# A change to a kernel

A Trainium2 kernel in raw Bass. Each change is traced through the code before it is run; then its result is given, and at the end why.

## The inputs

From the reference program:

~~~python
kernel_name = 'mk_adaln_d1_jaxref_r8_ef8d47'
~~~

The reference program's inputs, by name, type and shape:

~~~text
L0_attn_x: float32 [16, 256, 128]
L0_attn_inW_f: float32 [512, 128]
L0_attn_convW_f: float32 [256, 1, 4]
L0_attn_convB_f: float32 [256]
L0_attn_xpW_f: float32 [40, 256]
L0_attn_dtW_f: float32 [256, 8]
L0_attn_dtB_f: float32 [256]
L0_attn_Alog_f: float32 [256, 16]
L0_attn_Dp_f: float32 [256]
L0_attn_outW_f: float32 [128, 256]
L0_attn_inW_b: float32 [512, 128]
L0_attn_convW_b: float32 [256, 1, 4]
L0_attn_convB_b: float32 [256]
L0_attn_xpW_b: float32 [40, 256]
L0_attn_dtW_b: float32 [256, 8]
L0_attn_dtB_b: float32 [256]
L0_attn_Alog_b: float32 [256, 16]
L0_attn_Dp_b: float32 [256]
L0_attn_outW_b: float32 [128, 256]
L0_ffn_router_w: float32 [8, 128]
L0_ffn_w1: float32 [8, 128, 256]
L0_ffn_w2: float32 [8, 256, 128]
L0_c: float32 [16, 128]
L0_wmod: float32 [128, 768]
~~~

## The kernel

This version passes the check below. Parts that the changes do not touch are left out, as marked.

~~~python
import concourse.bass as bass
from concourse import mybir
from contextlib import ExitStack
F32 = mybir.dt.float32
BF16 = mybir.dt.bfloat16
U32 = mybir.dt.uint32
ALU = mybir.AluOpType
ACT = mybir.ActivationFunctionType
P = 128
BATCH, SEQ, DM = 16, 256, 128
DI, NS, DTR, TAPS = 256, 16, 8, 4
ND = DI // P
NE, FH = 8, 256
KF = FH // P
CB = 2
CT = CB * SEQ
NCH = BATCH // CB
TT = CT // P
W = ND * CT
PAD = SEQ + 1
WP = ND * CB * PAD
NSTEP = 2 * NS
RING = 4
AHEAD = 3
LEAD = 2
GB = 4
EPS = 1e-5
NORM = 2 * TT + 6
FIELDS = [("ident", P), ("sel32", 32), ("iota8", NE),
          ("inw", 2 * 2 * DI), ("xpw", 2 * ND * P), ("dtw", 2 * DI), ("convw", 2 * ND * TAPS), ("convb", 2 * ND),
          ("dtb", 2 * ND), ("alog", 2 * ND * NS), ("dp", 2 * ND), ("rw", NE),
          ("outw", 2 * ND * DM), ("w1", NE * FH), ("w2", NE * KF * DM)]
AT, NW = {}, 0
for _name, _n in FIELDS:
    AT[_name] = (NW, NW + _n)
    NW += _n
EARLY = AT["rw"][1]
STAGE_USES = ["xiB0", "xiB1", "zB0", "out", "attT", "zB1", "ln2T", "xdB", "router", "dtB0", "ffn0", "dtB1", "ffn1",
              "ffn2", "ffn3", "ln1T", "xiF0", "xiF1", "ffn4", "zF0", "ffn5", "zF1", "ffn6", "ffn7",
              "xdF", "dtF0", "dtF1"]
AFTER = [u for u in STAGE_USES if u in ("out", "attT", "ln2T", "router") or u.startswith("ffn")]
BEFORE_B = ["xiB0", "xiB1", "zB0", "zB1", "xdB", "dtB0", "dtB1"]
BEFORE_F = ["ln1T", "xiF0", "xiF1", "zF0", "zF1", "xdF", "dtF0", "dtF1"]
def build(nc, x_l, modpack, wpack, out_l):
    ctx = ExitStack()
    with ctx:
        def sb(name, shape, dt=F32):
            return ctx.enter_context(nc.sbuf_tensor(name, shape, dt))
        def pb(name, shape=(P, CT), dt=F32):
            return ctx.enter_context(nc.psum_tensor(name, list(shape), dt))
        def sem(name):
            return ctx.enter_context(nc.semaphore(name))
        wt = sb("wt", [P, NW])
        def field(name):
            return wt[:, AT[name][0]:AT[name][1]]
# ... lines 56 to 86 left out
        xc = sb("xc", [P, ND, CT])
# ... lines 88 to 92 left out
        sp_e = sb("sp_e", [P, ND, CT])
        sp_l = sb("sp_l", [P, ND, CT])
        sp_r = sb("sp_r", [P, ND, CT])
        delta = sb("delta", [P, 2, ND, CT])
        du = sb("du", [P, 2, ND, CT])
# ... lines 98 to 134 left out
        def seqs(buf, r):
            return buf[:, r, :].rearrange("p (k b t) -> p k b t", k=ND, b=CB)[:, :, :, 0:SEQ]
# ... lines 137 to 147 left out
        dt_full, dt_act, expln_s, corr_done, delta_s = (sem("dt_full"), sem("dt_act"), sem("expln_s"),
                                                        sem("corr_done"), sem("delta_s"))
# ... lines 150 to 187 left out
        def wait_stage(pe, use, i, uses, before):
            k = uses.index(use)
            s, v = stage_reader(uses[k - 1], i) if k else before
            pe.wait_ge(s, v)
        block = ctx.enter_context(nc.Block())
        @block.sync
        def _(sp):
            def load_x_in(c):
                sp.dma_start(x_in[:].rearrange("p s d -> p (s d)"), x_l[c]).then_inc(x_in_loaded, 16)
            def load_x_res(c):
                sp.dma_start(x_res[:].rearrange("p s d -> p (s d)"), x_l[c]).then_inc(x_res_loaded, 16)
            def store(c):
                sp.wait_ge(out_s, 2 * (c + 1))
                sp.dma_start(out_l[c], out_t[:].rearrange("p s d -> p (s d)")).then_inc(stored, 16)
            sp.dma_start(state[:, 0, 0:BATCH + 6 * DM], modpack).then_inc(modpack_loaded, 16)
            load_x_in(0)
            sp.dma_start(wt[:, 0:EARLY], wpack[:, 0:EARLY]).then_inc(w_early, 16)
            sp.dma_start(wt[:, EARLY:NW], wpack[:, EARLY:NW]).then_inc(w_late, 16)
            sp.wait_ge(xn_done, TT)
            load_x_in(1)
            load_x_res(0)
            with sp.Fori(1, NCH - 1) as i:
                sp.wait_ge(xn_done, TT * (i + 1))
                load_x_in(i + 1)
                sp.wait_ge(x1_done, i)
                load_x_res(i)
                store(i - 1)
            sp.wait_ge(x1_done, NCH - 1)
            load_x_res(NCH - 1)
            store(NCH - 2)
            store(NCH - 1)
            sp.wait_ge(stored, 16 * NCH)
        @block.tensor
        def _(pe):
            def transpose_tiles(dst, src):
                for s in range(TT):
                    last = nc.tensor.transpose(dst[:, s * P:(s + 1) * P], src[:, s * P:(s + 1) * P], ident)
                return last
            def ln1T(c):
                pe.wait_ge(xn_done, TT * (c + 1))
                transpose_tiles(stage, xn[:].rearrange("p s d -> p (s d)")).then_inc(ln1_full, 1)
            def xi(q, d, k, c):
                pe.wait_ge(hT_done, CB * (c + 1))
                nc.tensor.matmul(stage[:], inw[:, d, k * P:(k + 1) * P], hT[:], start=True, stop=True).then_inc(xi_full, 1)
            def zz(q, d, k):
                nc.tensor.matmul(stage[:], inw[:, d, DI + k * P:DI + (k + 1) * P], hT[:],
                                 start=True, stop=True).then_inc(z_full, 1)
            def xd(q, d):
                pe.wait_ge(silu_s, 2 * q + 2)
                for k in range(ND):
                    last = nc.tensor.matmul(stage[:], xpw[:, d, k, :], u[:, d, k, :], start=(k == 0), stop=(k == ND - 1))
                last.then_inc(xd_full, 1)
            def dt(q, d, k):
                pe.wait_ge(cast_s, 2 * q + 2)
                nc.tensor.matmul(stage[:], dtw[32:32 + DTR, d, k * P:(k + 1) * P], dt_in[32:32 + DTR, :],
                                 start=True, stop=True).then_inc(dt_full, 1)
            def bcast_b(t, q, d, n, first=False):
                if n == 0:
                    pe.wait_ge(split_s, q + 1)
                if not first:
                    pe.wait_ge(b_copied, t)
                nc.tensor.matmul(ps_b[:], selector[:, n, :], parts[:, d, :], start=True, stop=True).then_inc(b_full, 1)
            def bcast_c(t, q, d, n, first=False):
                if not first:
                    pe.wait_ge(hc_done, t - 1)
                nc.tensor.matmul(ps_c[n % 2][:], selector[:, NS + n, :], parts[:, d, :],
                                 start=True, stop=True).then_inc(c_full, 1)
            def nsum(t, q, n, first=False):
                pe.wait_ge(hc_done, t + 1)
                if n == 0 and not first:
# ... lines 258 to 261 left out
            def outproj(c):
                pe.wait_ge(y2_done, 2 * (c + 1))
                for j in range(2 * ND):
                    d, k = j // ND, j % ND
                    last = nc.tensor.matmul(stage[:], outw[:, d, k, :], y2[:, d, k, :], start=(j == 0), stop=(j == 2 * ND - 1))
                last.then_inc(out_full, 1)
            def attT(c):
                pe.wait_ge(att_done, CB * (c + 1))
                transpose_tiles(stage, att).then_inc(attT_full, 1)
            def ln2T(c):
                pe.wait_ge(xn2_done, TT * (c + 1))
                transpose_tiles(stage, xn2[:].rearrange("p s d -> p (s d)")).then_inc(ln2_full, 1)
            def router(c):
                pe.wait_ge(h2T_done, CB * (c + 1))
                for s in range(TT):
                    last = nc.tensor.matmul(stage[:, s * NE:(s + 1) * NE], h2T[:, s * P:(s + 1) * P], rw,
                                            start=True, stop=True)
                last.then_inc(router_full, 1)
            def hidden0(c, e, first=False):
                if not first:
                    pe.wait_ge(hidden_copied, 2 * NE * c + 2 * e - 1)
                nc.tensor.matmul(ps_h[:], w1[:, e, 0:P], h2T[:], start=True, stop=True).then_inc(h_full, 1)
            def hidden1(c, e):
                nc.tensor.matmul(stage[:], w1[:, e, P:2 * P], h2T[:], start=True, stop=True).then_inc(h_full, 1)
            def expert_out(c, e, first=False):
                pe.wait_ge(gelu_done, NE * c + e + 1)
                if not first:
# ... lines 289 to 293 left out
                last.then_inc(o_full, 1)
            def side(use, i, uses, before):
                wait_stage(pe, use, i, uses, before)
                c = i - 1
# ... lines 298 to 309 left out
                else:
                    back = "B" in use
                    d, q, cc = (1, 2 * i + 1, i) if back else (0, 2 * i + 2, i + 1)
                    k = int(use[-1]) if use[-1].isdigit() else 0
                    if use.startswith("xi"):
                        xi(q, d, k, cc)
                    elif use.startswith("z"):
                        zz(q, d, k)
                    elif use.startswith("xd"):
                        xd(q, d)
                    else:
                        dt(q, d, k)
            PE_SIDE = {0: ["xiB0"], 1: ["xiB1"], 2: ["zB0"], 3: ["out"], 4: ["attT", "zB1"], 7: ["ln2T"],
                       8: ["xdB", "router"], 9: ["dtB0", "ffn0"], 10: ["dtB1", "ffn1"], 11: ["ffn2"], 12: ["ffn3"],
                       15: ["ln1T", "eo0"], 16: ["xiF0", "eo1"], 17: ["xiF1", "ffn4", "eo2"],
                       18: ["zF0", "ffn5", "eo3"], 19: ["zF1", "ffn6"], 20: ["ffn7"], 21: ["xdF"], 22: ["dtF0"],
                       23: ["dtF1"], 25: ["eo4"], 26: ["eo5"], 27: ["eo6"], 28: ["eo7"]}
            def iteration(i, uses, before, first=False, last=False):
                q0 = 2 * i
                if first:
                    for s in range(AHEAD):
                        bcast_b(s, 0, 0, s, first=(s == 0))
                    bcast_c(0, 0, 0, 0, first=True)
                for s in range(NSTEP):
                    d, n = s // NS, s % NS
                    t = NSTEP * i + s
                    more = not (last and s == NSTEP - 1)
                    d1, n1 = ((s + 1) // NS) % 2, (s + 1) % NS
                    q1 = q0 + (s + 1) // NS
                    if not (last and s + AHEAD >= NSTEP):
                        bcast_b(t + AHEAD, q0 + (s + AHEAD) // NS, ((s + AHEAD) // NS) % 2, (s + AHEAD) % NS)
                    for use in PE_SIDE.get(s, []):
                        if use.startswith("eo"):
                            if "ffn0" in uses:
                                e = int(use[2:])
                                expert_out(i - 1, e, first=(e == 0 and isinstance(i, int) and i == 1))
                        elif use in uses:
                            if use.startswith("ffn"):
                                e = int(use[3:])
                                hidden0(i - 1, e, first=(e == 0 and isinstance(i, int) and i == 1))
                            side(use, i, uses, before)
                    if more:
                        bcast_c(t + 1, q1, d1, n1, first=(first and s == 0))
                    if s > 0:
                        nsum(t - 1, q0 + (s - 1) // NS, (s - 1) % NS, first=(first and s == 1))
                    elif not first:
                        nsum(t - 1, q0 - 1, NS - 1)
# ... lines 357 to 393 left out
        def _(act):
            def xn1(c):
                act.wait_ge(ln1_s, NORM * (c + 1))
                for s in range(TT):
                    nc.scalar.activation(xn[:, s, :], x_in[:, s, :], ACT.Identity, scale=rstd[:, s:s + 1],
                                         bias=shift[:, s:s + 1]).then_inc(xn_done, 1)
            def modulate1(c):
                act.wait_ge(ln1_full, c + 1)
                for b in range(CB):
                    nc.scalar.activation(hT[:, b * SEQ:(b + 1) * SEQ], stage[:, b * SEQ:(b + 1) * SEQ], ACT.Identity,
                                         scale=mods[:, 1, bass.ds(CB * c + b, 1)],
                                         bias=mods[:, 0, bass.ds(CB * c + b, 1)]).then_inc(hT_done, 1)
            def xpad_copy(q, d, k):
                act.wait_ge(xi_full, ND * q + k + 1)
                at = (TAPS - 1) if d == 0 else 0
                nc.scalar.copy(xpad[:, d, k, :, at:at + SEQ],
                               stage[:].rearrange("p (b t) -> p b t", b=CB)).then_inc(xpad_done, 1)
            def tap0(q, d, k, first=False):
                act.wait_ge(xpad_done, ND * q + k + 1)
                if k == 0 and not first:
                    act.wait_ge(delta_s, 4 * (q - 1) + 1)
                at = 0 if d == 0 else TAPS - 1
                nc.scalar.activation(xc[:, k, :].rearrange("p (b t) -> p b t", b=CB), xpad[:, d, k, :, at:at + SEQ],
                                     ACT.Identity, scale=convw[:, d, k, 0:1], bias=convb[:, d, k:k + 1]
                                     ).then_inc(tap0_done, 1)
            def z_copy(q, d, k, first=False):
                act.wait_ge(z_full, ND * q + k + 1)
                if not first:
                    act.wait_ge(y2_done, q - 1)
                nc.scalar.copy(sz[:, d, k, :], stage[:]).then_inc(z_copied, 1)
            def silus(q, d):
                act.wait_ge(z_copied, ND * (q + 1))
                nc.scalar.activation(sz[:, d], sz[:, d], ACT.Silu).then_inc(silu_s, 1)
                act.wait_ge(conv_s, ND * (TAPS - 1) * (q + 1))
                nc.scalar.activation(u[:, d], xc[:], ACT.Silu).then_inc(silu_s, 1)
            def casts(q, d):
                act.wait_ge(xd_full, q + 1)
                nc.scalar.copy(dt_in[32:32 + DTR, :], stage[32:32 + DTR, :]).then_inc(cast_s, 1)
                nc.scalar.copy(parts[:, d, :], stage[:]).then_inc(cast_s, 1)
            def dt_acts(q, d, k, first=False):
                act.wait_ge(dt_full, ND * q + k + 1)
                if k == 0 and not first:
                    act.wait_ge(delta_s, 4 * (q - 1) + 3)
                nc.scalar.activation(sp_e[:, k, :], stage[:], ACT.Abs, bias=dtb[:, d, k:k + 1]).then_inc(dt_act, 1)
                nc.scalar.activation(sp_r[:, k, :], stage[:], ACT.Relu, bias=dtb[:, d, k:k + 1]).then_inc(dt_act, 1)
            def exp_ln(q):
                act.wait_ge(dt_act, 2 * ND * (q + 1))
                nc.scalar.activation(sp_e[:], sp_e[:], ACT.Exp, scale=-1.0).then_inc(expln_s, 1)
                act.wait_ge(expln_s, 2 * q + 1)
                nc.scalar.activation(sp_l[:], sp_e[:], ACT.Ln, bias=1.0).then_inc(expln_s, 1)
            def step(t, q, d, n, head):
                r = n % RING
                act.wait_ge(b_full, t + 1)
                if head >= RING:
                    act.wait_ge(drive_done, t - RING + 1)
                nc.scalar.copy(b_sb[:, r, :], ps_b[:]).then_inc(b_copied, 1)
                if n == 0:
                    act.wait_ge(delta_s, 4 * q + 3)
                if head >= RING:
                    act.wait_ge(scan_done, t - RING + 1)
                else:
                    act.wait_ge(zeroed, 1)
                for k in range(ND):
                    nc.scalar.activation(seqs(decay, r)[:, k], delta[:, d, k, :].rearrange("p (b t) -> p b t", b=CB),
                                         ACT.Exp, scale=amat[:, d, k, n:n + 1]).then_inc(decay_done, 1)
            def att_scale(c):
                act.wait_ge(out_full, c + 1)
                for b in range(CB):
                    nc.scalar.activation(att[:, b * SEQ:(b + 1) * SEQ], stage[:, b * SEQ:(b + 1) * SEQ], ACT.Identity,
                                         scale=mods[:, 2, bass.ds(CB * c + b, 1)]).then_inc(att_done, 1)
            def xn2_(c):
                act.wait_ge(ln2_s, NORM * (c + 1))
                for s in range(TT):
                    nc.scalar.activation(xn2[:, s, :], x1[:, s, :], ACT.Identity, scale=rstd2[:, s:s + 1],
                                         bias=shift2[:, s:s + 1]).then_inc(xn2_done, 1)
            def modulate2(c):
                act.wait_ge(ln2_full, c + 1)
                for b in range(CB):
                    nc.scalar.activation(h2T[:, b * SEQ:(b + 1) * SEQ], stage[:, b * SEQ:(b + 1) * SEQ], ACT.Identity,
                                         scale=mods[:, 4, bass.ds(CB * c + b, 1)],
                                         bias=mods[:, 3, bass.ds(CB * c + b, 1)]).then_inc(h2T_done, 1)
            def gate_exp(c):
                act.wait_ge(gap_done, c + 1)
                nc.scalar.activation(gap_e[:], gap[:], ACT.Exp).then_inc(gap_exp, 1)
            def hidden_copy(c, e, head=False):
                for k in range(KF):
                    act.wait_ge(h_full, 2 * NE * c + 2 * e + k + 1)
                    if k == 0 and not head:
                        act.wait_ge(o_full, NE * c + e - GB + 1)
                    nc.scalar.copy(g[:, e % GB, k, :], (ps_h if k == 0 else stage)[:]).then_inc(hidden_copied, 1)
            def gelus(c, e0):
                act.wait_ge(hidden_copied, 2 * NE * c + 2 * (e0 + GB))
                for e in range(e0, e0 + GB):
                    nc.scalar.activation(g[:, e % GB], g[:, e % GB], ACT.Gelu).then_inc(gelu_done, 1)
            def side(s, i, after=True, before=True, first=False, second=False):
                c = i - 1
                qb, qf = 2 * i + 1, 2 * i + 2
                if s == 0:
                    xpad_copy(qb, 1, 0)
                elif s == 1:
                    xpad_copy(qb, 1, 1)
                    tap0(qb, 1, 0)
                elif s == 2:
                    tap0(qb, 1, 1)
                    z_copy(qb, 1, 0, first)
                elif s == 3 and after:
                    att_scale(c)
                elif s == 4:
                    z_copy(qb, 1, 1, first)
                elif s == 6 and after:
                    xn2_(c)
                elif s == 7:
                    if after:
                        modulate2(c)
                    silus(qb, 1)
                elif s == 8:
                    casts(qb, 1)
                elif s == 9:
                    dt_acts(qb, 1, 0)
                    if after:
                        gate_exp(c)
                        hidden_copy(c, 0, second)
                elif s == 10:
                    dt_acts(qb, 1, 1)
                    if after:
                        hidden_copy(c, 1, second)
                elif s == 11 and after:
                    hidden_copy(c, 2, second)
                elif s == 12:
                    if after:
                        hidden_copy(c, 3, second)
                    exp_ln(qb)
                    if after:
                        gelus(c, 0)
                elif s == 14 and before:
                    xn1(i + 1)
                elif s == 15 and before:
                    modulate1(i + 1)
                elif s == 16 and before:
                    xpad_copy(qf, 0, 0)
                elif s == 17:
                    if before:
                        xpad_copy(qf, 0, 1)
                        tap0(qf, 0, 0)
                    if after:
                        hidden_copy(c, 4)
                elif s == 18:
                    if before:
                        tap0(qf, 0, 1)
                        z_copy(qf, 0, 0)
                    if after:
                        hidden_copy(c, 5)
                elif s == 19:
                    if before:
                        z_copy(qf, 0, 1)
                    if after:
                        hidden_copy(c, 6)
                elif s == 20:
                    if after:
                        hidden_copy(c, 7)
                    if before:
                        silus(qf, 0)
                elif s == 21 and before:
                    casts(qf, 0)
                elif s == 22 and before:
                    dt_acts(qf, 0, 0)
                elif s == 23 and before:
                    dt_acts(qf, 0, 1)
                elif s == 24:
                    if before:
                        exp_ln(qf)
                    if after:
                        gelus(c, 4)
            def iteration(i, first=False, **kw):
                for s in range(NSTEP):
                    step(NSTEP * i + s, 2 * i + s // NS, s // NS, s % NS, s if first else RING)
                    side(s - LEAD, i, first=first, **kw)
            act.wait_ge(modpack_loaded, 16)
            nc.scalar.activation(silu_c[:], ct, ACT.Silu).then_inc(silu_c_done, 1)
            act.wait_ge(w_early, 16)
            act.wait_ge(mod_full, 1)
            nc.scalar.copy(mods[:].rearrange("p j b -> p (j b)"), stage[:, 0:6 * BATCH]).then_inc(mods_s, 1)
            for r in range(BATCH // 4):
                act.wait_ge(gb_full, r + 1)
                nc.scalar.copy(gb_rows[:, 4 * r:4 * r + 4, :].rearrange("p b d -> p (b d)"), ps_h[:]).then_inc(gb_s, 1)
# ... lines 579 to 610 left out
        def _(dve):
            def norm_stats(src, st, m, v, s_, hold, c):
# ... lines 613 to 618 left out
                dve.wait_ge(s_, NORM * c + 2 * TT)
                nc.vector.tensor_scalar(v[:], m[:, :, 1], EPS, None, ALU.add).then_inc(s_, 1)
            def norm_root(m, v, rs, tmp, sh, s_, seed_done, c):
                n0 = NORM * c + 2 * TT + 1
                dve.wait_ge(seed_done, c + 1)
                nc.vector.tensor_tensor(tmp[:], rs[:], rs[:], ALU.mult).then_inc(s_, 1)
                dve.wait_ge(s_, n0 + 1)
                nc.vector.tensor_tensor(tmp[:], tmp[:], v[:], ALU.mult).then_inc(s_, 1)
                dve.wait_ge(s_, n0 + 2)
                nc.vector.tensor_scalar(tmp[:], tmp[:], -0.5, 1.5, ALU.mult, ALU.add).then_inc(s_, 1)
                dve.wait_ge(s_, n0 + 3)
                nc.vector.tensor_tensor(rs[:], rs[:], tmp[:], ALU.mult).then_inc(s_, 1)
                dve.wait_ge(s_, n0 + 4)
                nc.vector.scalar_tensor_tensor(out=sh[:], in0=m[:, :, 0], scalar=-1.0, in1=rs[:], op0=ALU.mult,
                                               op1=ALU.mult).then_inc(s_, 1)
            def ln1(c, first=False):
                dve.wait_ge(x_in_loaded, 16 * (c + 1))
                if not first:
                    dve.wait_ge(xn_done, TT * c)
                norm_stats(x_in, stats, mv, var, ln1_s, 0, c)
            def ln1_root(c):
                norm_root(mv, var, rstd, newton, shift, ln1_s, seed1, c)
            def taps(q, d, k):
                v = xc[:, k, :].rearrange("p (b t) -> p b t", b=CB)
                for j in range(1, TAPS):
                    if j == 1:
                        dve.wait_ge(tap0_done, ND * q + k + 1)
                    else:
                        dve.wait_ge(conv_s, (TAPS - 1) * (ND * q + k) + j - 1)
                    at = j if d == 0 else TAPS - 1 - j
                    nc.vector.scalar_tensor_tensor(out=v, in0=xpad[:, d, k, :, at:at + SEQ],
                                                   scalar=convw[:, d, k, j:j + 1], in1=v, op0=ALU.mult,
                                                   op1=ALU.add).then_inc(conv_s, 1)
            def residue(q, d):
                dve.wait_ge(cast_s, 2 * (q + 1))
                nc.vector.tensor_tensor(rest[64:128, :], stage[64:128, :], parts[64:128, d, :],
                                        ALU.subtract).then_inc(rest_done, 1)
                dve.wait_ge(rest_done, q + 1)
                nc.vector.tensor_copy(parts[64:128, d, :], rest[64:128, :]).then_inc(mid_done, 1)
                dve.wait_ge(mid_done, q + 1)
                nc.vector.tensor_tensor(parts[96:128, d, :], rest[96:128, :], parts[96:128, d, :],
                                        ALU.subtract).then_inc(split_s, 1)
            def correction(q):
                dve.wait_ge(expln_s, 2 * q + 1)
                nc.vector.tensor_scalar(xc[:], sp_e[:], 1.0, -1.0, ALU.add, ALU.add).then_inc(corr_done, 1)
# ... lines 664 to 680 left out
            def residual(c):
                dve.wait_ge(attT_full, c + 1)
                dve.wait_ge(x_res_loaded, 16 * (c + 1))
                if not (isinstance(c, int) and c == 0):
                    dve.wait_ge(out_s, 2 * c)
                nc.vector.tensor_tensor(x1[:].rearrange("p s d -> p (s d)"), stage[:],
                                        x_res[:].rearrange("p s d -> p (s d)"), ALU.add).then_inc(x1_done, 1)
            def ln2(c):
                dve.wait_ge(x1_done, c + 1)
                norm_stats(x1, stats2, mv2, var2, ln2_s, 1, c)
            def ln2_root(c):
                norm_root(mv2, var2, rstd2, newton2, shift2, ln2_s, seed2, c)
            def route_a(c):
                dve.wait_ge(router_full, c + 1)
                nc.vector.tensor_copy(logits[:].rearrange("p s e -> p (s e)"), stage[:, 0:TT * NE]).then_inc(logits_done, 1)
                dve.wait_ge(logits_done, c + 1)
                nc.vector.memset(held[0:1, 2:3], 0.0)
                n0 = 2 * TT + 7
                for s in range(TT):
                    nc.vector.max(top[:, s, :], logits[:, s, :]).then_inc(route_s, 1)
                dve.wait_ge(route_s, n0 * c + TT)
                nc.vector.memset(held[0:1, 3:4], 0.0)
                for s in range(TT):
                    nc.vector.max_index(top_i[:, s, :], top[:, s, :], logits[:, s, :]).then_inc(route_s, 1)
                nc.vector.tensor_tensor(gap[:], top[:, :, 1:2], top[:, :, 0:1], ALU.subtract).then_inc(gap_done, 1)
                dve.wait_ge(route_s, n0 * c + 2 * TT)
                nc.vector.tensor_copy(top_f[:], top_i[:, :, 0:2]).then_inc(route_s, 1)
            def route_b(c):
                n0 = 2 * TT + 7
                k0 = n0 * c + 2 * TT + 1
                dve.wait_ge(gap_exp, c + 1)
                nc.vector.tensor_scalar(gate[:, :, 0:1], gap_e[:], 1.0, None, ALU.add).then_inc(route_s, 1)
                dve.wait_ge(route_s, k0 + 1)
                nc.vector.reciprocal(gate[:, :, 1:2], gate[:, :, 0:1]).then_inc(route_s, 1)
                dve.wait_ge(route_s, k0 + 2)
                nc.vector.tensor_tensor(gate[:, :, 2:3], gate[:, :, 1:2], gap_e[:], ALU.mult).then_inc(route_s, 1)
                for j in range(2):
                    nc.vector.tensor_tensor(pick[:, j], iota8.unsqueeze(1).to_broadcast([P, TT, NE]),
                                            top_f[:, :, j:j + 1].to_broadcast([P, TT, NE]), ALU.is_equal).then_inc(route_s, 1)
                dve.wait_ge(route_s, k0 + 5)
                nc.vector.tensor_tensor(pick[:].rearrange("p j s e -> p s j e"), pick[:].rearrange("p j s e -> p s j e"),
                                        gate[:, :, 1:3].unsqueeze(3).to_broadcast([P, TT, 2, NE]),
                                        ALU.mult).then_inc(route_s, 1)
                dve.wait_ge(route_s, k0 + 6)
                nc.vector.tensor_tensor(wexp[:], pick[:, 0], pick[:, 1], ALU.add).then_inc(wexp_done, 1)
            def combine(c, e):
                dve.wait_ge(o_full, NE * c + e + 1)
                if e == 0:
                    dve.wait_ge(wexp_done, c + 1)
                    if not (isinstance(c, int) and c == 0):
                        dve.wait_ge(out_s, 2 * c)
                else:
                    dve.wait_ge(comb_s, NE * TT * c + TT * e)
                for s in range(TT):
                    src = ps_o[:, s * DM:(s + 1) * DM]
                    if e == 0:
                        nc.vector.tensor_scalar(acc[:, s, :], src, wexp[:, s, 0:1], None, ALU.mult).then_inc(comb_s, 1)
                    else:
                        nc.vector.scalar_tensor_tensor(out=acc[:, s, :], in0=src, scalar=wexp[:, s, e:e + 1],
                                                       in1=acc[:, s, :], op0=ALU.mult, op1=ALU.add).then_inc(comb_s, 1)
            def side(s, i, after=True, before=True, first=False):
                c = i - 1
                qb, qf = 2 * i + 1, 2 * i + 2
                if s == 1 and after:
                    y_out_b(c)
                elif s == 2:
                    taps(qb, 1, 0)
                elif s == 3:
                    taps(qb, 1, 1)
                elif s == 4 and after:
                    residual(c)
                    ln2(c)
                elif s == 5 and after:
                    ln2_root(c)
                elif s == 8:
                    residue(qb, 1)
                    if after:
                        route_a(c)
                elif s == 10 and after:
                    route_b(c)
                elif s == 12 and before:
                    ln1(i + 1)
                elif s == 13:
                    correction(qb)
                    if before:
                        ln1_root(i + 1)
                elif s == 17:
                    y_out_f(i)
                elif s == 18 and before:
                    taps(qf, 0, 0)
                elif s == 19 and before:
                    taps(qf, 0, 1)
                elif s == 21 and before:
                    residue(qf, 0)
                elif s == 25 and before:
                    correction(qf)
                e = {15: 0, 16: 1, 17: 2, 18: 3, 25: 4, 26: 5, 27: 6, 28: 7}.get(s)
                if e is not None and after:
                    combine(c, e)
            def y_out_b(c):
                y_pass(2 * c + 1, 1, c)
            def y_out_f(c):
                y_pass(2 * c, 0, c)
            def y_pass(q, d, c):
                dve.wait_ge(summed, NS * (q + 1))
                if not (isinstance(c, int) and c == 0):
                    dve.wait_ge(out_full, c)
                for k in range(ND):
                    nc.vector.scalar_tensor_tensor(out=y2[:, d, k, :], in0=u[:, d, k, :], scalar=dp[:, d, k:k + 1],
                                                   in1=ps_y[k][:], op0=ALU.mult, op1=ALU.add).then_inc(y_read, 1)
            def iteration(i, first=False, **kw):
                for s in range(NSTEP):
                    t = NSTEP * i + s
                    scan(t, 2 * i + s // NS, s // NS, s % NS, s if first else RING)
                    if not (first and s == 0):
                        times_c(t - 1, (s - 1) % NS, s - 1 if first else RING)
                    side(s, i, first=first, **kw)
# ... lines 798 to 801 left out
            dve.wait_ge(mods_s, 1)
            nc.vector.tensor_scalar(mods[:, 1], mods[:, 1], 1.0, None, ALU.add).then_inc(mods_s, 1)
            nc.vector.tensor_scalar(mods[:, 4], mods[:, 4], 1.0, None, ALU.add).then_inc(mods_s, 1)
            nc.vector.scalar_tensor_tensor(out=mod_t[:, 0], in0=mods[:, 2], scalar=-1.0, in1=mods[:, 2], op0=ALU.mult,
                                           op1=ALU.max).then_inc(mods_s, 1)
            nc.vector.tensor_scalar(mod_t[:, 1], mods[:, 2], 0.0, 0.5, ALU.is_ge, ALU.subtract).then_inc(mods_s, 1)
            dve.wait_ge(mods_s, 5)
            nc.vector.scalar_tensor_tensor(out=mods[:, 2], in0=mod_t[:, 0], scalar=0.25, in1=mod_t[:, 1], op0=ALU.max,
                                           op1=ALU.mult).then_inc(mods_s, 1)
            dve.wait_ge(w_early, 16)
            nc.vector.tensor_copy(selector[:], field("sel32").unsqueeze(2).to_broadcast([P, 2 * NS, P])).then_inc(sel_done, 1)
# ... lines 813 to 817 left out
            nc.vector.tensor_scalar(amat[:].rearrange("p r k n -> p (r k n)"),
                                    amat[:].rearrange("p r k n -> p (r k n)"), -1.0, None, ALU.mult).then_inc(a_neg, 1)
            dve.wait_ge(gb_s, BATCH // 4)
            hv = hc[:].rearrange("p a k t -> p (a k t)")
            gv = gb_rows[:].rearrange("p b d -> p (b d)")
            nc.vector.scalar_tensor_tensor(out=hv, in0=gv, scalar=-1.0, in1=gv, op0=ALU.mult, op1=ALU.max).then_inc(gb_fix, 1)
            dve.wait_ge(gb_fix, 1)
            nc.vector.tensor_scalar(gv, gv, 0.0, 0.5, ALU.is_ge, ALU.subtract).then_inc(gb_fix, 1)
            dve.wait_ge(gb_fix, 2)
            nc.vector.tensor_scalar(hv, hv, 0.25, 2.0, ALU.max, ALU.mult).then_inc(gb_fix, 1)
            dve.wait_ge(gb_fix, 3)
            nc.vector.tensor_tensor(gv, gv, hv, ALU.mult).then_inc(gb_fix, 1)
            dve.wait_ge(gb_fix, 4)
            iteration(0, first=True, after=False)
# ... lines 832 to 840 left out
            ln2_root(c)
            route_a(c)
            route_b(c)
            for e in range(NE):
                combine(c, e)
        @block.gpsimd
        def _(pool):
            def root_seed(v, rs, s_, seed_done, used, c):
                pool.wait_ge(s_, NORM * c + 2 * TT + 1)
                if not (isinstance(c, int) and c == 0):
                    pool.wait_ge(used, TT * c)
                nc.gpsimd.tensor_tensor(rs[:], v[:], minus_half[:], ALU.pow).then_inc(seed_done, 1)
            def deltas(q, d):
                pool.wait_ge(expln_s, 2 * (q + 1))
                pool.wait_ge(corr_done, q + 1)
                nc.gpsimd.tensor_tensor(sp_e[:], sp_e[:], xc[:], ALU.subtract).then_inc(delta_s, 1)
                pool.wait_ge(delta_s, 4 * q + 1)
                nc.gpsimd.tensor_tensor(sp_e[:], sp_e[:], sp_l[:], ALU.add).then_inc(delta_s, 1)
                pool.wait_ge(delta_s, 4 * q + 2)
                nc.gpsimd.tensor_tensor(delta[:, d], sp_e[:], sp_r[:], ALU.add).then_inc(delta_s, 1)
                pool.wait_ge(delta_s, 4 * q + 3)
                nc.gpsimd.tensor_tensor(du[:, d], delta[:, d], u[:, d], ALU.mult).then_inc(delta_s, 1)
            def drive_step(t, q, d, n, head):
                r = n % RING
                pool.wait_ge(b_copied, t + 1)
                if n == 0:
                    pool.wait_ge(delta_s, 4 * (q + 1))
                if head >= RING:
                    pool.wait_ge(scan_done, t - RING + 1)
                else:
                    pool.wait_ge(zeroed, 1)
                nc.gpsimd.tensor_tensor(seqs(drive, r), du[:, d].rearrange("p k (b t) -> p k b t", b=CB),
                                        b_sb[:, r, :].rearrange("p (b t) -> p b t", b=CB).unsqueeze(1)
                                        .to_broadcast([P, ND, CB, SEQ]), ALU.mult).then_inc(drive_done, 1)
            def gate_y(q, d):
                pool.wait_ge(y_read, ND * (q + 1))
                nc.gpsimd.tensor_tensor(y2[:, d], y2[:, d], sz[:, d], ALU.mult).then_inc(y2_done, 1)
            def finish(c):
                pool.wait_ge(comb_s, NE * TT * (c + 1))
                if not (isinstance(c, int) and c == 0):
                    pool.wait_ge(stored, 16 * c)
                nc.gpsimd.tensor_tensor(out_t[:].rearrange("p (b s) d -> p b s d", b=CB),
                                        acc[:].rearrange("p (b s) d -> p b s d", b=CB),
                                        gb_rows[:, bass.ds(CB * c, CB), :].unsqueeze(2)
                                        .to_broadcast([P, CB, TT // CB, DM]), ALU.mult).then_inc(out_s, 1)
                pool.wait_ge(out_s, 2 * c + 1)
                nc.gpsimd.tensor_tensor(out_t[:], out_t[:], x1[:], ALU.add).then_inc(out_s, 1)
            def iteration(i, first=False, after=True, before=True):
                for s in range(NSTEP):
                    drive_step(NSTEP * i + s, 2 * i + s // NS, s // NS, s % NS, s if first else RING)
                    side = s - LEAD
                    if side == 1 and after:
                        gate_y(2 * i - 1, 1)
                    elif side == 4 and after:
                        root_seed(var2, rstd2, ln2_s, seed2, xn2_done, i - 1)
                    elif side == 12 and before:
                        root_seed(var, rstd, ln1_s, seed1, xn_done, i + 1)
                    elif side == 13:
                        deltas(2 * i + 1, 1)
                    elif side == 17:
                        gate_y(2 * i, 0)
                    elif side == 25 and before:
                        deltas(2 * i + 2, 0)
                    elif side == 28 and after:
                        finish(i - 1)
            nc.gpsimd.memset(minus_half[:], -0.5).then_inc(half_set, 1)
            nc.gpsimd.memset(xpad[:], 0.0).then_inc(pool_zeroed, 1)
            pool.wait_ge(half_set, 1)
            root_seed(var, rstd, ln1_s, seed1, xn_done, 0)
            deltas(0, 0)
            iteration(0, first=True, after=False)
            iteration(1)
            pool.wait_ge(gb_fix, 4)
            with pool.Fori(2, NCH - 1) as i:
                iteration(i)
            iteration(NCH - 1, before=False)
            gate_y(2 * NCH - 1, 1)
            root_seed(var2, rstd2, ln2_s, seed2, xn2_done, NCH - 1)
            finish(NCH - 1)
def kernel(**inputs):
    import numpy as np
    import concourse.bacc as bacc
    from concourse.bass_utils import run_bass_kernel_spmd as run
    a = {k: np.asarray(v) for k, v in inputs.items()}
    pack = np.zeros((P, NW), np.float32)
    def put(name, value):
        lo, hi = AT[name]
        pack[:, lo:hi] = value.reshape(P, hi - lo)
    def both(name):
        return [a[f"L0_attn_{name}_f"], a[f"L0_attn_{name}_b"]]
    def channels(v):
        return v.reshape(ND, P, -1).transpose(1, 0, 2)
# ... lines 933 to 937 left out
    put("iota8", np.tile(np.arange(NE, dtype=np.float32), (P, 1)))
# ... lines 939 to 962 left out
    args = [nc.dram_tensor(k, v.shape, mybir.dt.from_np(v.dtype), kind="ExternalInput").ap() for k, v in arrays.items()]
    args.append(nc.dram_tensor("out_l", x_l.shape, F32, kind="ExternalOutput").ap())
# ... lines 965 to 968 left out
~~~

## The check

Each version is built for the chip and then run in the instruction-level simulator with its race detector on. The run must end, and the outputs must be finite and agree with the reference within bounds. A version can fail by a data race, a semaphore race, a deadlock, NaN or inf, wrong values, a read of memory that it has not written, or a refusal by the build. The simulator fills memory that was never written with NaN and refuses most reads of bytes that still belong to an earlier tile.

## Change 1, to the kernel above

~~~diff
--- before.py
+++ after.py
@@ -21,8 +21,8 @@
 WP = ND * CB * PAD
 NSTEP = 2 * NS
 RING = 4
-AHEAD = 3
-LEAD = 2
+AHEAD = 4
+LEAD = AHEAD - 1
 GB = 4
 EPS = 1e-5
 NORM = 2 * TT + 6
@@ -35,9 +35,9 @@
     AT[_name] = (NW, NW + _n)
     NW += _n
 EARLY = AT["rw"][1]
-STAGE_USES = ["xiB0", "xiB1", "zB0", "out", "attT", "zB1", "ln2T", "xdB", "router", "dtB0", "ffn0", "dtB1", "ffn1",
-              "ffn2", "ffn3", "ln1T", "xiF0", "xiF1", "ffn4", "zF0", "ffn5", "zF1", "ffn6", "ffn7",
-              "xdF", "dtF0", "dtF1"]
+STAGE_USES = ["xiB0", "xiB1", "zB0", "zB1", "out", "xdB", "attT", "dtB0", "dtB1", "ln2T",
+              "router", "ffn0", "ffn1", "ln1T", "xiF0", "ffn2", "xiF1", "ffn3", "zF0", "zF1",
+              "xdF", "ffn4", "dtF0", "ffn5", "dtF1", "ffn6", "ffn7"]
 AFTER = [u for u in STAGE_USES if u in ("out", "attT", "ln2T", "router") or u.startswith("ffn")]
 BEFORE_B = ["xiB0", "xiB1", "zB0", "zB1", "xdB", "dtB0", "dtB1"]
 BEFORE_F = ["ln1T", "xiF0", "xiF1", "zF0", "zF1", "xdF", "dtF0", "dtF1"]
@@ -206,12 +206,16 @@
             sp.wait_ge(xn_done, TT)
             load_x_in(1)
             load_x_res(0)
-            with sp.Fori(1, NCH - 1) as i:
+            def loads(i):
                 sp.wait_ge(xn_done, TT * (i + 1))
                 load_x_in(i + 1)
                 sp.wait_ge(x1_done, i)
                 load_x_res(i)
-                store(i - 1)
+            loads(1)
+            with sp.Fori(2, NCH - 1) as i:
+                store(i - 2)
+                loads(i)
+            store(NCH - 3)
             sp.wait_ge(x1_done, NCH - 1)
             load_x_res(NCH - 1)
             store(NCH - 2)
@@ -319,11 +323,11 @@
                         xd(q, d)
                     else:
                         dt(q, d, k)
-            PE_SIDE = {0: ["xiB0"], 1: ["xiB1"], 2: ["zB0"], 3: ["out"], 4: ["attT", "zB1"], 7: ["ln2T"],
-                       8: ["xdB", "router"], 9: ["dtB0", "ffn0"], 10: ["dtB1", "ffn1"], 11: ["ffn2"], 12: ["ffn3"],
-                       15: ["ln1T", "eo0"], 16: ["xiF0", "eo1"], 17: ["xiF1", "ffn4", "eo2"],
-                       18: ["zF0", "ffn5", "eo3"], 19: ["zF1", "ffn6"], 20: ["ffn7"], 21: ["xdF"], 22: ["dtF0"],
-                       23: ["dtF1"], 25: ["eo4"], 26: ["eo5"], 27: ["eo6"], 28: ["eo7"]}
+            PE_SIDE = {0: ["xiB0"], 1: ["xiB1"], 2: ["zB0"], 3: ["zB1"], 4: ["out"], 5: ["xdB"], 6: ["attT"],
+                       7: ["dtB0"], 8: ["dtB1"], 10: ["ln2T"], 12: ["router", "ffn0"], 13: ["ffn1"],
+                       14: ["ln1T"], 15: ["xiF0", "ffn2"], 16: ["xiF1", "ffn3"], 17: ["zF0"], 18: ["zF1"],
+                       21: ["eo0", "xdF"], 22: ["eo1", "ffn4"], 23: ["eo2", "dtF0", "ffn5"],
+                       24: ["eo3", "dtF1", "ffn6"], 25: ["ffn7"], 28: ["eo4"], 29: ["eo5"], 30: ["eo6"], 31: ["eo7"]}
             def iteration(i, uses, before, first=False, last=False):
                 q0 = 2 * i
                 if first:
@@ -493,77 +497,77 @@
                 elif s == 1:
                     xpad_copy(qb, 1, 1)
                     tap0(qb, 1, 0)
+                    tap0(qb, 1, 1)
                 elif s == 2:
-                    tap0(qb, 1, 1)
                     z_copy(qb, 1, 0, first)
-                elif s == 3 and after:
+                elif s == 3:
+                    z_copy(qb, 1, 1, first)
+                    silus(qb, 1)
+                elif s == 4 and after:
                     att_scale(c)
-                elif s == 4:
-                    z_copy(qb, 1, 1, first)
-                elif s == 6 and after:
-                    xn2_(c)
+                elif s == 5:
+                    casts(qb, 1)
                 elif s == 7:
+                    dt_acts(qb, 1, 0)
+                elif s == 8:
+                    dt_acts(qb, 1, 1)
+                    exp_ln(qb)
                     if after:
-                        modulate2(c)
-                    silus(qb, 1)
-                elif s == 8:
-                    casts(qb, 1)
-                elif s == 9:
-                    dt_acts(qb, 1, 0)
-                    if after:
-                        gate_exp(c)
-                        hidden_copy(c, 0, second)
-                elif s == 10:
-                    dt_acts(qb, 1, 1)
-                    if after:
-                        hidden_copy(c, 1, second)
-                elif s == 11 and after:
-                    hidden_copy(c, 2, second)
+                        xn2_(c)
+                elif s == 10 and after:
+                    modulate2(c)
                 elif s == 12:
                     if after:
-                        hidden_copy(c, 3, second)
-                    exp_ln(qb)
+                        hidden_copy(c, 0, second)
+                    if before:
+                        xn1(i + 1)
+                elif s == 13 and after:
+                    hidden_copy(c, 1, second)
+                    gate_exp(c)
+                elif s == 14 and before:
+                    modulate1(i + 1)
+                elif s == 15:
+                    if before:
+                        xpad_copy(qf, 0, 0)
                     if after:
-                        gelus(c, 0)
-                elif s == 14 and before:
-                    xn1(i + 1)
-                elif s == 15 and before:
-                    modulate1(i + 1)
-                elif s == 16 and before:
-                    xpad_copy(qf, 0, 0)
-                elif s == 17:
+                        hidden_copy(c, 2, second)
+                elif s == 16:
                     if before:
                         xpad_copy(qf, 0, 1)
                         tap0(qf, 0, 0)
+                        tap0(qf, 0, 1)
                     if after:
-                        hidden_copy(c, 4)
-                elif s == 18:
+                        hidden_copy(c, 3, second)
+                elif s == 17 and before:
+                    z_copy(qf, 0, 0)
+                elif s == 18 and before:
+                    z_copy(qf, 0, 1)
+                elif s == 19:
                     if before:
-                        tap0(qf, 0, 1)
-                        z_copy(qf, 0, 0)
+                        silus(qf, 0)
+                    if after:
+                        gelus(c, 0)
+                elif s == 21 and before:
+                    casts(qf, 0)
+                elif s == 22 and after:
+                    hidden_copy(c, 4)
+                elif s == 23:
+                    if before:
+                        dt_acts(qf, 0, 0)
                     if after:
                         hidden_copy(c, 5)
-                elif s == 19:
+                elif s == 24:
                     if before:
-                        z_copy(qf, 0, 1)
+                        dt_acts(qf, 0, 1)
                     if after:
                         hidden_copy(c, 6)
-                elif s == 20:
+                elif s == 25:
                     if after:
                         hidden_copy(c, 7)
                     if before:
-                        silus(qf, 0)
-                elif s == 21 and before:
-                    casts(qf, 0)
-                elif s == 22 and before:
-                    dt_acts(qf, 0, 0)
-                elif s == 23 and before:
-                    dt_acts(qf, 0, 1)
-                elif s == 24:
-                    if before:
                         exp_ln(qf)
                     if after:
-                        gelus(c, 4)
+                        gelus(c, GB)
             def iteration(i, first=False, **kw):
                 for s in range(NSTEP):
                     step(NSTEP * i + s, 2 * i + s // NS, s // NS, s % NS, s if first else RING)
@@ -747,36 +751,38 @@
                     taps(qb, 1, 0)
                 elif s == 3:
                     taps(qb, 1, 1)
-                elif s == 4 and after:
+                elif s == 6 and after:
                     residual(c)
                     ln2(c)
-                elif s == 5 and after:
-                    ln2_root(c)
-                elif s == 8:
+                elif s == 7:
                     residue(qb, 1)
                     if after:
-                        route_a(c)
-                elif s == 10 and after:
+                        ln2_root(c)
+                elif s == 8 and before:
+                    ln1(i + 1)
+                elif s == 10 and before:
+                    ln1_root(i + 1)
+                elif s == 11:
+                    correction(qb)
+                elif s == 12 and after:
+                    route_a(c)
+                elif s == 14 and after:
                     route_b(c)
-                elif s == 12 and before:
-                    ln1(i + 1)
-                elif s == 13:
-                    correction(qb)
-                    if before:
-                        ln1_root(i + 1)
                 elif s == 17:
                     y_out_f(i)
                 elif s == 18 and before:
                     taps(qf, 0, 0)
                 elif s == 19 and before:
                     taps(qf, 0, 1)
-                elif s == 21 and before:
+                elif s == 23 and before:
                     residue(qf, 0)
-                elif s == 25 and before:
+                elif s == 27 and before:
                     correction(qf)
-                e = {15: 0, 16: 1, 17: 2, 18: 3, 25: 4, 26: 5, 27: 6, 28: 7}.get(s)
+                e = {22: 0, 23: 1, 24: 2, 25: 3, 29: 4, 30: 5, 31: 6}.get(s)
                 if e is not None and after:
                     combine(c, e)
+                if s == 31 and after:
+                    combine(c, 7)
             def y_out_b(c):
                 y_pass(2 * c + 1, 1, c)
             def y_out_f(c):
@@ -850,16 +856,20 @@
                 if not (isinstance(c, int) and c == 0):
                     pool.wait_ge(used, TT * c)
                 nc.gpsimd.tensor_tensor(rs[:], v[:], minus_half[:], ALU.pow).then_inc(seed_done, 1)
-            def deltas(q, d):
-                pool.wait_ge(expln_s, 2 * (q + 1))
-                pool.wait_ge(corr_done, q + 1)
-                nc.gpsimd.tensor_tensor(sp_e[:], sp_e[:], xc[:], ALU.subtract).then_inc(delta_s, 1)
-                pool.wait_ge(delta_s, 4 * q + 1)
-                nc.gpsimd.tensor_tensor(sp_e[:], sp_e[:], sp_l[:], ALU.add).then_inc(delta_s, 1)
-                pool.wait_ge(delta_s, 4 * q + 2)
-                nc.gpsimd.tensor_tensor(delta[:, d], sp_e[:], sp_r[:], ALU.add).then_inc(delta_s, 1)
-                pool.wait_ge(delta_s, 4 * q + 3)
-                nc.gpsimd.tensor_tensor(du[:, d], delta[:, d], u[:, d], ALU.mult).then_inc(delta_s, 1)
+            def delta_part(q, d, part):
+                if part == 0:
+                    pool.wait_ge(expln_s, 2 * (q + 1))
+                    pool.wait_ge(corr_done, q + 1)
+                    nc.gpsimd.tensor_tensor(sp_e[:], sp_e[:], xc[:], ALU.subtract).then_inc(delta_s, 1)
+                elif part == 1:
+                    pool.wait_ge(delta_s, 4 * q + 1)
+                    nc.gpsimd.tensor_tensor(sp_e[:], sp_e[:], sp_l[:], ALU.add).then_inc(delta_s, 1)
+                elif part == 2:
+                    pool.wait_ge(delta_s, 4 * q + 2)
+                    nc.gpsimd.tensor_tensor(delta[:, d], sp_e[:], sp_r[:], ALU.add).then_inc(delta_s, 1)
+                else:
+                    pool.wait_ge(delta_s, 4 * q + 3)
+                    nc.gpsimd.tensor_tensor(du[:, d], delta[:, d], u[:, d], ALU.mult).then_inc(delta_s, 1)
             def drive_step(t, q, d, n, head):
                 r = n % RING
                 pool.wait_ge(b_copied, t + 1)
@@ -885,35 +895,36 @@
                                         .to_broadcast([P, CB, TT // CB, DM]), ALU.mult).then_inc(out_s, 1)
                 pool.wait_ge(out_s, 2 * c + 1)
                 nc.gpsimd.tensor_tensor(out_t[:], out_t[:], x1[:], ALU.add).then_inc(out_s, 1)
-            def iteration(i, first=False, after=True, before=True):
+            def iteration(i, first=False, after=True, before=True, ends=True):
                 for s in range(NSTEP):
                     drive_step(NSTEP * i + s, 2 * i + s // NS, s // NS, s % NS, s if first else RING)
-                    side = s - LEAD
-                    if side == 1 and after:
+                    if s == 1 and ends:
+                        finish(i - 2)
+                    if s == 2 and after:
                         gate_y(2 * i - 1, 1)
-                    elif side == 4 and after:
+                    elif s == 6 and after:
                         root_seed(var2, rstd2, ln2_s, seed2, xn2_done, i - 1)
-                    elif side == 12 and before:
+                    elif s == 8 and before:
                         root_seed(var, rstd, ln1_s, seed1, xn_done, i + 1)
-                    elif side == 13:
-                        deltas(2 * i + 1, 1)
-                    elif side == 17:
+                    elif 12 <= s < 16:
+                        delta_part(2 * i + 1, 1, s - 12)
+                    elif s == 18:
                         gate_y(2 * i, 0)
-                    elif side == 25 and before:
-                        deltas(2 * i + 2, 0)
-                    elif side == 28 and after:
-                        finish(i - 1)
+                    elif 28 <= s and before:
+                        delta_part(2 * i + 2, 0, s - 28)
             nc.gpsimd.memset(minus_half[:], -0.5).then_inc(half_set, 1)
             nc.gpsimd.memset(xpad[:], 0.0).then_inc(pool_zeroed, 1)
             pool.wait_ge(half_set, 1)
             root_seed(var, rstd, ln1_s, seed1, xn_done, 0)
-            deltas(0, 0)
-            iteration(0, first=True, after=False)
-            iteration(1)
+            for part in range(4):
+                delta_part(0, 0, part)
+            iteration(0, first=True, after=False, ends=False)
+            iteration(1, ends=False)
             pool.wait_ge(gb_fix, 4)
             with pool.Fori(2, NCH - 1) as i:
                 iteration(i)
             iteration(NCH - 1, before=False)
+            finish(NCH - 2)
             gate_y(2 * NCH - 1, 1)
             root_seed(var2, rstd2, ln2_s, seed2, xn2_done, NCH - 1)
             finish(NCH - 1)
~~~

### Trace

1. The hunks, in order.
- `AHEAD` 3→4 and `LEAD` 2→3: PE issues `bcast_b` four steps ahead; ACT runs `side(s - 3)`. Touches `ps_b`, `b_sb`, `b_full`, `b_copied`, `drive_done`.
- `STAGE_USES` is reordered: the chain of writers of the PSUM tensor `stage`.
- SP: `loads(i)`, and `store(i - 2)` now stands before the loads; touches `out_s`, `stored`, `xn_done`, `x1_done`.
- `PE_SIDE`: new steps; `eo4`..`eo7` at 28..31.
- ACT `side`: new steps; the last branch is `s == 25`.
- DVE `side`: `residue(qb)` at 7, `residual` at 6, `residue(qf)` at 23, `combine` at 22..25 and 29..31.
- Pool: `deltas` split into `delta_part`, same four operations and the same `delta_s` counts.
- Pool `iteration`: raw `s` instead of `s - LEAD`, `finish(i - 2)` at `s == 1`, an extra `finish(NCH - 2)` at the tail.

2. Operands and space. No instruction gets an operand in another tensor or of another shape and no tensor is added; the shifted chunk indices of `finish(i - 2)` and `store(i - 2)` stay in range, so there is nothing here for the build to refuse. `gelus(c, GB)` equals `gelus(c, 4)`. ACT's side index reaches 31 − 3 = 28, which covers branch 25. `delta_part` on Pool touches SBUF tensors only.

3. Left out: `scan`, `times_c`, `nsum` (part), `stage_reader`, `expert_out` (part) and the prologues and epilogues of PE, ACT and DVE. The steps below use printed waits only.

4. How far the engines can drift. PE at step s first runs `bcast_b(t + 4)`, which waits `b_copied >= t + 4`, so ACT must have copied step t+3. ACT `step(t+3)` waits `drive_done >= t + 3 - RING + 1 = t`, so Pool must have finished drive t−1. ACT runs `side(s)` right after `step(s + 3)`, matching PE's side use at s. PE's `bcast_c(t + 1)` waits `hc_done >= t` and `nsum(t - 1)` waits `hc_done >= t`. From `hc_done` naming and `times_c(t - 1)` in DVE step s, that count arrives in DVE step s, after DVE `side(s - 1)`.

5. First prologue. `bcast_b(0..3)`: t=1,2,3 wait `b_copied` 1,2,3, which ACT steps 0,1,2 give with `head < RING`. ACT `side(-3..-1)` matches no branch. Step 0 of PE issues `bcast_b(4)`, waiting `b_copied >= 4`; ACT step 3 has `head = 3` and no drive wait. This closes.

6. Backward path, PE steps 0 to 4, i = 0 (qb = 1). `xiB0` at 0 is copied in ACT side 0; `xiB1` at 1 in side 1 with both `tap0`. `tap0(1,1,0)` waits `delta_s >= 1`, given by Pool's `delta_part(0,0,0)`. `silus(qb)` in ACT side 3 waits `conv_s >= 12`, which DVE gives in sides 2 and 3. DVE step 3 needs `drive_done` and `decay_done` for step 3, already issued by ACT before side 3, and `c_full` for step 2, issued by PE at step 1. That resolves.

7. `xdB` and its readers. PE step 5 issues `bcast_b(9)` and then `xdB`, writing `stage`. Readers of that result: ACT `casts` (side 5), and DVE `residue`, whose first line reads `stage[64:128, :]`. `residue(qb, 1)` now stands in DVE side 7. In the passing version it stood in side 8, the same step as `xdB`, and before the next `stage` use at PE step 8 or 9.

8. Does the next writer of `stage` come before `residue`, for i ≥ 1? With `after` true, `STAGE_USES` puts `attT` after `xdB`, at PE step 6. On DVE, side 6 runs `residual(c)`, which waits `dve.wait_ge(attT_full, c + 1)` and reads `stage`; side 7 runs `residue(qb, 1)`, which needs the `xdB` contents of `stage`. DVE executes in program order, so `residual` precedes `residue`. Two readings of the unseen `stage_reader("xdB")` exist. If it names a semaphore of `residue` (`rest_done`, the last read of `stage`), `attT` waits for DVE side 7, and DVE side 6 waits for `attT`: a cycle. If it names only `cast_s`, `attT` overwrites `stage` before `residue` reads it. In the passing version the use after `xdB` was `router` with no wait of its own on `residue`, and the first iteration had `dtB0` next, which waits only `cast_s`; since that version passes the race detector, `wait_stage` must order the next writer behind the `residue` read. That points to the cycle.

9. Is there an earlier stop in iteration 0? There `after` is false, so the uses lack `attT`, and `dtB0` at PE step 7 follows `xdB`. It waits for `residue` in DVE side 7. DVE step 7 needs `times_c(6)`, so `c_full` for step 6, issued at PE step 5, and scan 7, fed by ACT step 7 and Pool drive 7. PE steps 5 and 6 need `hc_done >= 6`, from DVE step 6. All are reachable, so DVE side 7 runs and `dtB0` proceeds.

10. Iteration 0, the turn to the backward pass. PE step 12 issues `bcast_b(16)` with n = 0, waiting `split_s >= 2`, given at DVE side 7. ACT step 16 waits `delta_s >= 7`: Pool parts at s = 12, 13, 14, needing `correction` (DVE side 11) and `exp_ln` (ACT side 8, after step 11). Pool drive 14 needs `b_copied >= 15`, which precedes ACT step 16. ACT side 13 follows, and PE step 13's `bcast_b(17)` waits on `b_copied >= 17`. DVE side 11 needs `c_full` of step 10 and, for `correction`, `expln_s >= 3` from `exp_ln` in ACT side 8. No cycle.

11. Forward path in iteration 0. `xdF` is at PE 21; with no `ffn4`, the next use is `dtF0` at PE 23, waiting for `residue(qf)` at DVE side 23. DVE step 23 needs `c_full` of step 22, issued at PE 21. This passes as in step 9. `exp_ln(qf)` follows ACT step 28, `correction` is DVE side 27, whose scan 27 is fed earlier; Pool part 0 runs after drive 28. ACT step 32 waits `delta_s >= 11`, from Pool s = 30, which needs `b_copied >= 31` only. Iteration 0 completes.

12. Iteration 1, t = 32 + s, c = 0. `out` at PE 4 waits `y2_done >= 2`: `gate_y(0,0)` ran at Pool s = 18, `gate_y(1,1)` at Pool s = 2 after DVE side 1. `xdB` at PE 5 follows `att_scale`. PE step 6 reaches `attT` and waits for the reader of `xdB`. DVE side 6 reaches `residual(0)` and waits `attT_full >= 1`. Neither moves, and the other engines stall on `b_full`, `c_full` and `scan_done`.

13. The same shape recurs later: `ffn4` at PE 22 follows `xdF` and waits for `residue(qf)` at DVE side 23, while DVE side 22 runs `combine(c, 0)` on `eo0` from PE 21, which is available; DVE step 23 needs `c_full` of step 22, also issued. That one would resolve.

14. The delayed `finish`. `residual(c)` for c ≥ 1 waits `out_s >= 2c`; up to c = NCH − 2, `finish(c - 1)` now runs at Pool s = 1 of iteration c + 1, before DVE side 6, and `finish(NCH - 2)` runs at Pool's tail. SP `store(i - 2)` waits `out_s >= 2(i - 1)`, met by the same `finish`. These counts agree, and are never reached.

15. Weighing. Iteration 0 shows no printed race or stall. In iteration 1 the pair `attT` at PE step 6 and `residue` at DVE side 7, behind `residual` at side 6, is inverted on every schedule. With the wait that the passing version needs on the `residue` read, PE and DVE wait on each other; only if that wait were absent would it show as a race on `stage`. The forecast is a deadlock.

Verdict before the run: it deadlocks (chance of passing: 4 in 100).

### Result

The version deadlocked.

~~~text
DeadlockException: Deadlock detected!
simulate(): machine quiescent with 6 timeline(s) still parked — deadlock:
  Core 0: DVE waits for PE, PE waits for DVE.
  The program has branches, so an instruction said to be still to come may never run.
  Core 0: DVE is stuck at I-4001 (EventSemaphore, just before kernel.py:690): attT_full (Sem149) is 0 and must be >= 1. PE I-514 (Matmult, kernel.py:228) would add 1, but comes 4 instructions after I-510, where PE is stuck; 3 more instructions would add to it.
  Core 0: PE is stuck at I-510 (EventSemaphore, just before kernel.py:228): rest_done (Sem130) is 3 and must be >= 4. DVE I-4025 (TensorTensor, kernel.py:658) would add 1, but comes 16 instructions after I-4001, where DVE is stuck; 4 more instructions would add to it.
  Core 0: SP is stuck at I-62 (DMACopy, kernel.py:198): x1_done (Sem150) is 0 and must be >= 1. DVE I-4002 (TensorTensor, kernel.py:690) would add 1, but comes 1 instruction after I-4001, where DVE is stuck; 3 more instructions would add to it.
  Core 0: ACT is stuck at I-2386 (EventSemaphore, just before kernel.py:441): dt_full (Sem132) is 6 and must be >= 7. PE I-524 (Matmult, kernel.py:246) would add 1, but comes 10 instructions after I-510, where PE is stuck; 9 more instructions would add to it.
  Core 0: PL is stuck at I-5739 (TensorTensor, kernel.py:858): ln2_s (Sem151) is 0 and must be >= 9. DVE I-4004 (BNStats, kernel.py:618) would add 1, but comes 2 instructions after I-4001, where DVE is stuck; 55 more instructions would add to it.
~~~

## Trying a fix

Steps 8 and 12 found it: PE at I-510, before `attT`, needs `rest_done` 4 (`qb` = 3) from `residue`, I-4025; DVE at I-4001, in `residual`, needs `attT_full` 1. The repair must run `residue(qb, 1)` before `residual(c)`, matching the new stage order.

~~~diff
--- before.py
+++ after.py
@@ -752,11 +752,11 @@
                 elif s == 3:
                     taps(qb, 1, 1)
-                elif s == 6 and after:
-                    residual(c)
-                    ln2(c)
-                elif s == 7:
+                elif s == 6:
                     residue(qb, 1)
                     if after:
-                        ln2_root(c)
+                        residual(c)
+                        ln2(c)
+                elif s == 7 and after:
+                    ln2_root(c)
                 elif s == 8 and before:
                     ln1(i + 1)
~~~

`residue` now needs only ACT `casts` at side 5, fed by `xdB` at PE step 5, so `rest_done` reaches 4 before DVE asks for `attT_full`. Counts and buffers stay the same. `combine(c, 7)` meets `eo7` in step 31 without a cycle, and the later `finish` matches its waits. The main risk is left-out code: the `before` passed to `xiB0` may still name `dtF1`, though `b_copied` likely orders ACT's copy of `ffn7` first. Chance of passing: 83 in 100.

The patched version passed the check.

The pass confirms that `residue(qb, 1)` at `s == 6`, ahead of `residual(c)`, closes the cycle, and that the new step tables hold with `residue(qf, 0)` left at `s == 23`; the patched version was not run on a chip. It is a cure: no wait is added and only one line of the change's DVE schedule moves. The forecast's doubt about `before` rested on left-out lines; no fault showed there.

## Why change 1 failed

`wait_stage` holds each use of `stage` but the first of an iteration's list (which waits for `before`) until the reader of the previous use has signalled, so an engine that reads several uses of that list has to read them in the order of `STAGE_USES`. In the earlier kernel DVE did: `residual` at `s == 4` followed `attT`, and at `s == 8` `residue` preceded `route_a`, matching `"xdB", "router"`.

A chip would hang too (not run): both waits are explicit, and the Trainium skill's page "Debugging Trainium Hangs" lists unsatisfiable semaphore waits as a cause of hangs.

The trace in hindsight. Step 8 found the inversion; step 12 placed it in iteration 1. Step 8 inferred the wait from left-out `stage_reader`; the message settles it as `rest_done`, so no race. Step 3 said that the later steps use printed waits only, which is false: steps 4, 6 and 8 rest on waits or counts in left-out `times_c`, `scan` and `stage_reader`. Step 4 guessed `hc_done` from left-out `times_c`; steps 9 to 11 rested on it, and the run passed iteration 0.

Step 6, `drive_done` and `decay_done` "already issued by ACT": only `decay_done` comes from ACT; `drive_done` comes from Pool's `drive_step`. Step 11, Pool s = 30 "needs `b_copied >= 31` only": `drive_step` there also waits for `scan_done >= 27`, and `delta_part` for `delta_s >= 10`. Step 12, engines "stall on `b_full`, `c_full` and `scan_done`": ACT waits for `dt_full`, Pool for `ln2_s`, SP for `x1_done`. Step 13 said that the `ffn4` pair "would resolve", and step 14 that the counts of the delayed `finish` agree; the failing run reached neither, and the patched version passed with both as the change wrote them.

To carry over. When side work is moved between steps in a kernel whose engines hand one shared buffer along a fixed chain of uses, list each reading engine's reads in its program order and check that it matches the writer's order. Trace the first iteration in which all the uses are active, since the opening iteration may omit the inverted pair.
